# A change to a kernel

A Trainium2 kernel in raw Bass. Each change is traced through the code before it is run; then its result is given, and at the end why.

## The inputs

From the reference program:

~~~python
kernel_name = 'mk_perceiver_d1_seqx_r4_191c13'
~~~

The reference program's inputs, by name, type and shape:

~~~text
x: float32 [128, 32, 1024]
ctx_1024: float32 [128, 257, 256]
mask_SxS2_ff0: float32 [32, 257]
L0_attn_Lambda_ri: float32 [64, 2]
L0_attn_p_ri: float32 [64, 2]
L0_attn_q_ri: float32 [64, 2]
L0_attn_Vc_ri: float32 [64, 64, 2]
L0_attn_Ct_ri: float32 [1, 64, 2]
L0_attn_Bp: float32 [64, 1]
L0_attn_D: float32 [1]
L0_attn_log_step: float32 [1]
L0_ffn_A_w: float32 [512, 1024]
L0_ffn_B_w: float32 [1024, 512]
L0_ffn_Wq_w: float32 [16, 1024]
L0_ffn_keys: float32 [64, 16]
~~~

## The kernel

This version passes the check below. Parts that the changes do not touch are left out, as marked.

~~~python
import math
from contextlib import ExitStack
import numpy as np
import concourse.bass as bass
from concourse import mybir
F32 = mybir.dt.float32
F32R = mybir.dt.float32r
I32 = mybir.dt.int32
ALU = mybir.AluOpType
ACT = mybir.ActivationFunctionType
AX = mybir.AxisListType
BATCHES, SEQ, DIM = 128, 32, 1024
CTX_LEN, CTX_DIM = 257, 256
HEADS, GROUPS = 32, 8
REP = HEADS // GROUPS
HEAD_DIM = DIM // HEADS
P = 128
BPT = P // SEQ
TILES = BATCHES // BPT
# ... lines 20 to 23 left out
STEPS = BPT * GROUPS
PAIRS = STEPS // 2
PW = SW
EPS = 1e-5
STATES = 64
FREQ8 = DIM // P
EXPERTS, RANK, TOPK, ROUTER = 64, 8, 16, 16
BOTTLE = EXPERTS * RANK
ZW = BOTTLE + EXPERTS
ZB = ZW // 2
SCALING = 32 / TOPK
FC = DIM // P
BC = BOTTLE // P
STRIP = P + DIM
KPAD = 2 * P
MAX_FLOAT = 3.0e38
TABLES = [("ar", 0, 8), ("ai", 8, 16), ("br", 16, 24), ("bi", 24, 32), ("cos", 32, 160),
          ("sin", 160, 288), ("wr", 288, 352), ("wi", 352, 416)]
S4_B, S4_SPREAD, S4_HAT, S4_COL, S4_ROWS = 2, 20, 114, 120, 121
# ... lines 43 to 49 stand in the diff
    + [(21, "q", 0, "prep"), (22, "q", 1, "prep"), (23, "last", 0, "prep")]
    + [(5, "out", 0, "d1"), (6, "out", 1, "d1"), (15, "u", 0, "d1"), (16, "u", 1, "d1")]
    + [(30, "z", 0, "d1"), (31, "z", 1, "d1"), (17, "g", 0, "d2")],
    key=lambda c: c[0])
RING = 3
LOOP_END = TILES - 2
UNITS = FC + 2 * BC
PLACED = ((0, BPT - 1), (BPT - 1, BPT))
assert len(CHUNKS) % RING == 0
LATE = ("out", "u", "z")
def slot(kind, k):
    return next(i for i, c in enumerate(CHUNKS) if c[1:3] == (kind, k)) % RING
def tile_of(it, kind, k):
    if kind in ("q", "last") or (kind, k) == ("k", 0):
        return it + 1
    if kind in ("out", "u", "z") or (kind, k) == ("pair", PAIRS - 1):
        return it - 1
    return it - 2 if kind == "g" else it
def at(tile, per, k):
    return tile * per + k
def wait(eng, sem, value):
    if isinstance(value, int) and value <= 0:
        return
    eng.wait_ge(sem, value)
def wait_apart(eng, sem, value, passed):
    if isinstance(value, int) and value <= 0:
        return
    eng.wait_ge(sem, value)
    if not isinstance(value, int):
        eng.sem_inc(passed, 1)
def build(nc, io):
    ctx = ExitStack()
    with ctx:
        def sb(name, shape, dt=F32):
            return ctx.enter_context(nc.sbuf_tensor(name, shape, dt))
        def sem(name):
            return ctx.enter_context(nc.semaphore(name))
# ... lines 87 to 89 left out
        wa_hi = sb("wa_hi", [P, FC, ZW], F32R)
        wa_lo = sb("wa_lo", [P, FC, ZW], F32R)
        wb_hi = sb("wb_hi", [P, BC, DIM], F32R)
        wb_lo = sb("wb_lo", [P, BC, DIM], F32R)
        neg_mask = sb("neg_mask", [P, CTX_LEN])
        xq = sb("xq", [P, DIM])
# ... lines 96 to 109 left out
        xr = sb("xr", [P, DIM])
        vl = sb("vl", [P, CTX_DIM])
        tmp = sb("tmp", [P, DIM])
        x1 = sb("x1", [P, DIM])
        un = sb("un", [P, DIM])
        qn = un[:].rearrange("p (h r c) -> p h r c", h=HALVES, r=REP)
        ut_hi = sb("ut_hi", [P, FC, P], F32R)
        ut_lo = sb("ut_lo", [P, FC, P], F32R)
        x2 = sb("x2", [P, DIM])
        zg = sb("zg", [P, BOTTLE])
        mirror = zg[:, 2 * P:3 * P]
        zt_hi = sb("zt_hi", [P, BC, P], F32R)
        zt_lo = sb("zt_lo", [P, BC, P], F32R)
        lns = [sb(f"lns{j}", [P, 20]) for j in range(3)]
        sc = sb("sc", [P, 4, EXPERTS])
        top = sb("top", [P, 2, 8])
        gate = sc[:, 2, :]
        cxl = sc[0:BPT].rearrange("p a e -> p (a e)")
        rt = sb("rt", [P, 4])
# ... lines 129 to 134 left out
        kpad = nc.dram_tensor("kpad", [KPAD + DIM], F32, kind="Internal").ap()
# ... lines 136 to 139 left out
        qt_done = sem("qt_done")
# ... lines 141 to 154 left out
        pt_done = sem("pt_done")
        pc_done = sem("pc_done")
        pv_done = sem("pv_done")
        o_done = sem("o_done")
        pl_done = sem("pl_done")
        den_moved = [sem(f"den_moved{b}") for b in range(BPT)]
        xr_loaded = sem("xr_loaded")
        rd_step = sem("rd_step")
        tm_done = sem("tm_done")
        ot_done = sem("ot_done")
        oa_done = sem("oa_done")
        x1_done = sem("x1_done")
        u_ready = sem("u_ready")
        ut_done = sem("ut_done")
        uh_done = sem("uh_done")
        ul_done = sem("ul_done")
# ... lines 171 to 177 stand in the diff
        f_done = sem("f_done")
        route = sem("route")
        ge_done = sem("ge_done")
        zg_done = sem("zg_done")
        gt_done = sem("gt_done")
        gh_done = sem("gh_done")
        gl_done = sem("gl_done")
        b_done = sem("b_done")
        x3_done = sem("x3_done")
        out_stored = sem("out_stored")
        ln_step = [sem(f"ln_step{j}") for j in range(3)]
        passed_sp, passed_pe, passed_dve, passed_pool = (sem(f"passed_{e}") for e in ("sp", "pe", "dve", "pool"))
        c_loaded = sem("c_loaded")
        m_loaded = sem("m_loaded")
        a_loaded = sem("a_loaded")
        b_loaded = sem("b_loaded")
        kp_stored = sem("kp_stored")
        strip_loaded = sem("strip_loaded")
        su_pool = sem("su_pool")
        su_mask = sem("su_mask")
        su_step = sem("su_step")
        su_s4 = sem("su_s4")
        su_dft = sem("su_dft")
# ... lines 201 to 206 stand in the diff
        out_dram = io["out"].rearrange("b s f -> (b s) f")
        context = io["ctx_1024"]
        def rows(ap, tile):
            return ap[bass.ds(tile * P, P), :]
        def run(iteration):
            iteration(-1, att=False, prep=True, d1=False, d2=False)
            iteration(0, att=True, prep=True, d1=False, d2=False)
            iteration(1, att=True, prep=True, d1=True, d2=False)
            with fori(2, LOOP_END) as it:
                iteration(it, att=True, prep=True, d1=True, d2=True)
            iteration(LOOP_END, att=True, prep=True, d1=True, d2=True)
            iteration(TILES - 1, att=True, prep=False, d1=True, d2=True)
            iteration(TILES, att=False, prep=False, d1=True, d2=True)
            iteration(TILES + 1, att=False, prep=False, d1=False, d2=True)
        stage = pr[:].rearrange("p a g c -> p (a g c)")
        stage_a = stage[:, 0:BC * DIM].rearrange("p (n f) -> p n f", f=DIM)
        second = GROUPS * PW
        stages_b = [buf.rearrange("p (o n) -> p o n", n=P) for buf in (
            stage[:, second:second + DIM], stage[:, second + DIM:second + 2 * DIM],
            ots[:].rearrange("p h r b s -> p (h r b s)"), un[:, :])]
# ... lines 227 to 232 stand in the diff
            tab[name] = x2[:, a:b]
        o = TABLES[-1][2]
        lam, pp, qq, ct = (x2[:, o + 2 * STATES * j:o + 2 * STATES * (j + 1)]
                           .rearrange("p (n t) -> p t n", t=2) for j in range(4))
        small = xr
        vc_sb, bp_sb = small[0:STATES, 0:2 * STATES], small[0:STATES, 2 * STATES:3 * STATES]
        log_step, d_col = small[:, 192:193], small[:, 193:194]
        b_state = small[0:STATES, 194:196]
        inv_step = small[:, 196:197]
        ahat = small[:, 200:232]
        kcol = small[:, 232:240]
        krow = small[0:FREQ8, 240:368]
        ps_spread, ps_dft, ps_rows = ps_o[:, 0:2 * STATES], ps_d[:, 0, 0:2 * FREQ8], ps_d[0:FREQ8, 1, 0:P]
        ktl_high, ktl_low = (ktl[:, j, :, :].rearrange("p h b -> p (h b)") for j in range(2))
        fori = None
        block = ctx.enter_context(nc.Block())
        @block.sync
        def _(sp):
# ... lines 251 to 269 left out
            constant(wq_sb, io["L0_ffn_Wq_w"])
            constant(keys_sb, io["L0_ffn_keys"])
            def load_a():
                sp.dma_start(stage_a, io["L0_ffn_A_w"].rearrange("(n p) f -> p n f", p=P)).then_inc(a_loaded, 16)
# ... lines 274 to 278 left out
            def store_kernel():
                sp.wait_ge(su_s4, S4_ROWS)
                sp.dma_start(kpad[KPAD:KPAD + DIM].rearrange("(a b) -> a b", b=P), krow).then_inc(kp_stored, 16)
# ... lines 282 to 289 left out
            def place_q(tile, j):
                b0, b1 = PLACED[j]
                wait_apart(sp, ql_done, at(tile, 2, 2), passed_sp)
                wait_apart(sp, s_done, at(tile, STEPS, GROUPS * b1 - STEPS), passed_sp)
# ... lines 294 to 319 left out
            def load_last(it, d2):
                wait_apart(sp, lt_done, at(it, 1, 1), passed_sp)
                if d2:
# ... lines 323 to 325 left out
            def iteration(it, att, prep, d1, d2):
                if not att and prep:
                    load_x(0)
                    load_last(it, d2)
# ... lines 330 to 337 left out
                for b in range(1, BPT):
                    if att:
# ... lines 340 to 343 left out
                        if prep and b == 2:
                            load_last(it, d2)
# ... lines 346 to 356 left out
                    if att and prep and b < BPT - 1:
                        load_context(it + 1, b - 1)
                if att and prep:
                    place_q(it + 1, 0)
                if prep:
                    place_k(it + 1, 0)
                if prep and not (isinstance(it, int) and it >= LOOP_END):
                    load_x(it + 2)
                if att and not d1:
                    load_strip()
                    sp.dma_start(xr[:], rows(x_rows, 0)).then_inc(xr_loaded, 16)
                if prep and not att:
                    sp.wait_ge(su_pe, BLOCKS + FC - 1)
                    load_b(0)
                    load_b(1)
                if att and prep:
                    load_context(it + 1, 2)
                if d2:
                    wait_apart(sp, x3_done, at(it, 2, -2), passed_sp)
                    sp.dma_start(rows(out_dram, it - 2), tmp[:]).then_inc(out_stored, 16)
            run(iteration)
            sp.wait_ge(out_stored, 16 * TILES)
        @block.tensor
        def _(pe):
            nonlocal fori
# ... lines 382 to 388 stand in the diff
                    pe.wait_ge(su_split, SPLIT_BLOCKS + j - 2)
                c, h = (j, 0) if j < FC else divmod(j - FC, 2)
                for k in range(4):
                    source = stage_a[:, k, c * P:(c + 1) * P] if j < FC else stages_b[c][:, 4 * h + k, :]
                    mm = pe.transpose(ps_d[:, j % 2, k * P:(k + 1) * P], source, ident[:, :])
                mm.then_inc(su_pe, 1)
            def keys_transpose():
                pe.wait_ge(c_loaded, 16 * 11)
# ... lines 397 to 402 stand in the diff
                mm.then_inc(su_pe, 1)
            def spread_b():
                pe.wait_ge(su_s4, S4_B)
                for t in range(2):
                    mm = pe.matmul(ps_spread[:, t * STATES:(t + 1) * STATES],
                                   b_state[:, t:t + 1].broadcast_to([STATES, P]),
                                   ident[0:STATES, 0:STATES], start=True, stop=True)
                mm.then_inc(su_dft, 1)
            def dft_product():
                pe.wait_ge(su_s4, S4_HAT)
                pe.wait_ge(su_split, SPLIT_BLOCKS + UNITS - 1)
                pe.matmul(ps_dft, tab["cos"], ahat[:, 0:16], start=True, stop=False, skip_group_check=True)
                pe.matmul(ps_dft, tab["sin"], ahat[:, 16:32], start=False, stop=True,
                          skip_group_check=True).then_inc(su_dft, 1)
            def kernel_rows():
                pe.wait_ge(su_s4, S4_COL)
# ... lines 419 to 426 left out
            free = [None] * RING
            def transposes(blocks, kind, k, tile, done, used):
                bank_k = slot(kind, k)
                if free[bank_k]:
                    wait(pe, *free[bank_k])
                for j, source in enumerate(blocks):
                    mm = pe.transpose(ps_r[bank_k][:, j * P:(j + 1) * P], source, ident[:, :])
                mm.then_inc(done, 1)
                free[bank_k] = used
            def q_chunk(tile, h):
                wait(pe, xq_used, at(tile, 2, 2))
                transposes([qn[:, h, r, :] for r in range(REP)], "q", h, tile, qt_done,
                           (ql_done, at(tile, 2, h + 1)))
            def last_chunk(tile):
                wait(pe, cxl_loaded, at(tile, 16, 16))
                bank_k = slot("last", 0)
                if free[bank_k]:
                    wait_apart(pe, free[bank_k][0], free[bank_k][1], passed_pe)
# ... lines 445 to 448 left out
                free[bank_k] = ll_done, at(tile, 1, 1)
# ... lines 450 to 453 left out
            def scores(it, n):
# ... lines 455 to 458 left out
                wait(pe, ms_done, at(it, STEPS, n - 1))
# ... lines 460 to 464 left out
            def pair_chunk(it, m):
                wait(pe, e_done, at(it, STEPS, 2 * m + 2))
# ... lines 467 to 469 left out
            def attend(it, hh):
                b, h = hh // 2, hh % 2
                wait(pe, pc_done, at(it, PAIRS, 2 * hh + 2))
                if isinstance(it, int) and it == 0 and hh == 0:
                    pe.wait_ge(su_s4, S4_SPREAD)
                if h == 0:
                    wait(pe, o_done, at(it, BPT, b))
                for j in range(TBLK):
                    for q in range(GPH):
                        g = GPH * h + q
                        mm = pe.matmul(ps_o[HEAD_DIM * q:HEAD_DIM * (q + 1), h * P:(h + 1) * P],
                                       cx[:, b, j, g * HEAD_DIM:(g + 1) * HEAD_DIM],
                                       pts[:, (2 * hh + q // 2) % 4, (2 * (q % 2) + j) * P:(2 * (q % 2) + j + 1) * P],
                                       start=(j == 0), stop=(j == TBLK - 1), skip_group_check=True)
                mm.then_inc(pv_done, 1)
            def out_chunk(tile, h):
# ... lines 486 to 495 stand in the diff
                           (gl_done, at(tile, 1, 1)))
            conv = [(k, c, min(max(c * P - 512 * k, 0), 256)) for k in range(2) for c in range(4 * k + 4)]
            def convolve(tile, k0, k1):
                for k, c, o0 in conv[k0:k1]:
                    if c == 0:
                        wait(pe, ul_done, at(tile, 2, k + 1))
                        wait(pe, zg_done, at(tile, 2, 0))
                        if isinstance(tile, int) and tile == 0:
                            pe.wait_ge(su_split, SPLIT_BLOCKS + UNITS + 2)
                    s0, w = P + 512 * k + o0 - c * P, 512 - o0
                    for j, (u, s) in enumerate(((ut_hi, strip_hi), (ut_hi, strip_lo), (ut_lo, strip_hi))):
                        mm = pe.matmul(ps_d[:, k, o0:512], u[:, c, :], s[:, s0:s0 + w],
                                       start=(c == 0 and j == 0), stop=(c == 4 * k + 3 and j == 2),
                                       skip_group_check=True)
                    if c == 4 * k + 3:
                        mm.then_inc(y_done, 1)
            def experts(tile, k, c0, c1):
                if c0 == 0:
                    wait(pe, zl_done, at(tile, 2, 2))
                    wait(pe, x3_done, at(tile, 2, 0))
                for c in range(c0, c1):
                    for j, (u, w) in enumerate(((ut_hi, wa_hi), (ut_hi, wa_lo), (ut_lo, wa_hi))):
                        mm = pe.matmul(ps_d[:, k, 0:ZB], u[:, c, :], w[:, c, k * ZB:(k + 1) * ZB],
                                       start=(c == 0 and j == 0), stop=(c == FC - 1 and j == 2))
                if c1 == FC:
                    mm.then_inc(f_done, 1)
            def expand(tile, k, c0, c1, d1):
                if c0 == 0:
                    wait(pe, gl_done, at(tile, 1, 1))
                    if d1:
                        wait(pe, x2_done, at(tile, 2, 2 + k + 1))
                for c in range(c0, c1):
                    for j, (u, w) in enumerate(((zt_hi, wb_hi), (zt_hi, wb_lo), (zt_lo, wb_hi))):
                        mm = pe.matmul(ps_d[:, k, :], u[:, c, :], w[:, c, k * 512:(k + 1) * 512],
                                       start=(c == 0 and j == 0), stop=(c == BC - 1 and j == 2))
                if c1 == BC:
                    mm.then_inc(b_done, 1)
            def chunk(it, kind, k):
                tile = tile_of(it, kind, k)
                if kind == "pair":
                    pair_chunk(tile, k)
                elif kind == "k":
                    k_chunk(tile, k)
                elif kind == "q":
                    q_chunk(tile, k)
                elif kind == "last":
                    last_chunk(tile)
# ... lines 543 to 551 stand in the diff
                            9: (0, 0, 1), 10: (0, 1, 2), 12: (0, 2, 4), 13: (0, 4, 6), 14: (0, 6, 8)}
            conv_steps = {17: (0, 2), 18: (2, 4), 19: (4, 5), 20: (5, 6), 21: (6, 7), 22: (7, 9),
                          23: (9, 10), 24: (10, 12)}
            def iteration(it, att, prep, d1, d2):
                has = {"att": att, "prep": prep, "d1": d1, "d2": d2}
                if not isinstance(it, int):
                    free[slot("z", 0)] = zl_done, at(it, 2, -3)
                    free[slot("z", 1)] = zl_done, at(it, 2, -2)
                    free[slot("pair", PAIRS - 2)] = pc_done, at(it, PAIRS, -1)
                if not att and prep:
                    spread_b()
                if att and not d1:
                    pe.wait_ge(su_split, 1)
                for n in range(STEPS):
                    if att:
                        scores(it, n)
                    if not att and prep:
                        if n == 12:
                            keys_transpose()
                        elif n == 14:
                            router_product()
                        elif n >= STEPS - FC:
                            weight_block(n - (STEPS - FC))
                    if att and not d1:
                        if n < UNITS - FC:
                            weight_block(FC + n)
                        elif n == 18:
                            dft_product()
                        elif n == 21:
                            kernel_rows()
                    if att and d1 and not d2:
                        if n in (1, 2, 4):
                            strip_part((1, 2, 4).index(n))
                    for when, kind, k, stage in CHUNKS:
                        if when == n and has[stage] and kind not in LATE:
                            chunk(it, kind, k)
                    if att and n >= 7 and n % 4 == 3:
                        attend(it, (n - 7) // 4)
                    if d2 and n in expert_steps:
# ... lines 591 to 595 left out
                    if d2 and n in (25, 26, 28, 29):
                        k = (n - 25) // 3
                        expand(it - 2, k, 2 * (n - 25 - 3 * k), 2 * (n - 24 - 3 * k), d1)
                    for when, kind, k, stage in CHUNKS:
                        if when == n and has[stage] and kind in LATE:
                            chunk(it, kind, k)
                if not isinstance(it, int):
                    last = LOOP_END - 1
                    free[slot("z", 0)] = zl_done, at(last, 2, -1)
                    free[slot("z", 1)] = zl_done, at(last, 2, 0)
                    free[slot("pair", PAIRS - 2)] = pc_done, at(last, PAIRS, PAIRS - 1)
            run(iteration)
        @block.scalar
        def _(act):
            nonlocal fori
            fori = act.Fori
            def copy(out, in_, scale=1.0):
                return act.activation(out, in_, ACT.Copy, scale=scale)
            def weight_high(j):
                act.wait_ge(su_pe, BLOCKS + j)
                if j < FC:
                    copy(wa_hi[:, j, 0:BOTTLE], ps_d[:, j % 2, :]).then_inc(su_act, 1)
                else:
                    c, h = divmod(j - FC, 2)
                    copy(wb_hi[:, c, h * 512:(h + 1) * 512], ps_d[:, j % 2, :], SCALING).then_inc(su_act, 1)
            def keys_copy():
                act.wait_ge(su_pe, KEYS)
                copy(keyt_sb, ps_s[0][0:ROUTER, 0:EXPERTS]).then_inc(su_act, 1)
# ... lines 624 to 631 left out
            act.activation(log_step, log_step, ACT.Exp).then_inc(su_step, 1)
            def exp(it, n):
                b, g = n // GROUPS, n % GROUPS
                wait(act, ms_done, at(it, STEPS, n + 1))
                if g == 0:
# ... lines 637 to 639 left out
                    if isinstance(it, int) and it == 0:
                        act.wait_ge(su_pe, BLOCKS + (UNITS if b else FC) - 1)
                act.activation(pr[:, b % 2, g, 0:CTX_LEN], ms[:, n % 2, 0:CTX_LEN], ACT.Exp,
                               bias=negmax[:, n % 4:n % 4 + 1], scale=-1.0,
                               accum_out=den[:, b, g:g + 1]).then_inc(e_done, 1)
            def k_high(tile, b):
                wait(act, kt_done, at(tile, BPT, b + 1))
                wait(act, s_done, at(tile, STEPS, GROUPS * (b - 1)))
# ... lines 648 to 650 left out
            def q_high(tile, h):
                wait(act, qt_done, at(tile, 2, h + 1))
# ... lines 653 to 663 left out
            def output(it, b):
                wait(act, pv_done, at(it, 2 * BPT, 2 * b + 2))
                wait(act, ot_done, at(it, 2, 0))
                copy(ots[:, :, :, b, :], ps_o[:, 0:2 * P].rearrange("p (h r s) -> p h r s", h=HALVES, r=REP)).then_inc(o_done, 1)
            def norm_high(tile, kind, h, ready, free, done):
                wait(act, ready, at(tile, 2, h + 1))
                wait(act, *free)
                copy(ut_hi[:, 4 * h:4 * h + 4, :], ps_r[slot(kind, h)][:].rearrange("p (c t) -> p c t", c=4)).then_inc(done, 1)
            def gated_high(tile):
                wait(act, gt_done, at(tile, 1, 1))
                wait(act, b_done, at(tile, 2, 0))
                copy(zt_hi[:, :, :], ps_r[slot("g", 0)][:].rearrange("p (c t) -> p c t", c=BC)).then_inc(gh_done, 1)
            def keep_residual(tile, h):
                wait(act, x2_done, at(tile, 2, h + 1))
                wait(act, x3_done, at(tile, 2, h - 1))
                cols = slice(h * 512, (h + 1) * 512)
# ... lines 680 to 686 stand in the diff
                        output(it - 1, BPT - 1)
# ... lines 688 to 695 stand in the diff
                            weight_high(n - (STEPS - FC))
                    if att and not d1 and n < UNITS - FC:
                        weight_high(FC + n)
                    if att and d1 and not d2 and n in (1, 2, 4):
                        strip_high((1, 2, 4).index(n))
                    if d1 and n == 1:
                        pair_copy(it - 1, PAIRS - 1)
                    if att and n >= 3 and n % 2 == 1:
                        pair_copy(it, (n - 3) // 2)
                    if att and n == 2:
                        k_high(it, 1)
                    if d2 and n == 5:
                        keep_residual(it - 2, 1)
                    if d2 and n == 11:
                        router_exp(it - 2)
                    if att and n == 10:
# ... lines 712 to 714 left out
                    if d1 and n in (15, 16):
                        norm_high(it - 1, "u", n - 15, ut_done, (f_done, at(it, 2, -2)), uh_done)
                    if att and n == 19:
                        k_high(it, 3)
                    if prep and n == 23:
                        last_high(it + 1)
                    if d2 and n == 17:
                        gated_high(it - 2)
                    if prep and n in (21, 22):
                        q_high(it + 1, n - 21)
                    if prep and n == 25:
# ... lines 726 to 728 left out
                    if d1 and n in (30, 31):
                        norm_high(it - 1, "z", n - 30, zt_done, (y_done, at(it, 2, 0)), zh_done)
            run(iteration)
        @block.gpsimd
        def _(pool):
# ... lines 734 to 748 left out
            def last_column(tile, b):
                wait_apart(pool, ll_done, at(tile, 1, 1), passed_pool)
                wait_apart(pool, s_done, at(tile, STEPS, GROUPS * (b - 1)), passed_pool)
# ... lines 752 to 755 left out
            def last_probs(it, b):
                wait_apart(pool, e_done, at(it, STEPS, GROUPS * (b + 1)), passed_pool)
# ... lines 758 to 773 left out
            def iteration(it, att, prep, d1, d2):
# ... lines 775 to 784 left out
                if prep:
# ... lines 786 to 790 left out
        def _(dve):
            nonlocal fori
            fori = dve.Fori
            def split(lo, source, hi, done):
                return dve.tensor_tensor(lo, source, hi.bitcast(F32), ALU.subtract).then_inc(done, 1)
            dve.wait_ge(m_loaded, 16 * REP)
            dve.tensor_scalar(neg_mask[:, 0:2 * P].rearrange("p (j t) -> p j t", j=TBLK),
                              mask_raw[:, 0:2 * P].rearrange("p (t j) -> p j t", j=TBLK),
                              -1.0, None, ALU.mult).then_inc(su_mask, 1)
            dve.tensor_scalar(neg_mask[:, 2 * P:CTX_LEN], mask_raw[:, 2 * P:CTX_LEN], -1.0, None,
                              ALU.mult).then_inc(su_mask, 1)
            def weight_low(j):
                dve.wait_ge(su_act, BLOCKS + j)
                if j < FC:
                    split(wa_lo[:, j, 0:BOTTLE], ps_d[:, j % 2, :], wa_hi[:, j, 0:BOTTLE], su_split)
                else:
                    c, h = divmod(j - FC, 2)
                    cols = slice(h * 512, (h + 1) * 512)
# ... lines 809 to 814 stand in the diff
                      wa_hi[:, :, BOTTLE:ZW], su_split)
            def strip_low_part(j):
                _, a, b, bank = strip_parts[j]
                dve.wait_ge(su_act, BLOCKS + UNITS + j)
                split(strip_lo[:, a:b], ps_d[:, bank, 0:b - a], strip_hi[:, a:b], su_split)
            link = [0]
            def linked():
                wait(dve, su_s4, link[0])
                return dve
            def chain(instruction):
                link[0] += 1
                instruction.then_inc(su_s4, 1)
            def tt(out, a, b, op):
                chain(linked().tensor_tensor(out, a, b, op))
            def s4_kernel():
                dve.wait_ge(c_loaded, 16 * 11)
                work = [w.rearrange("p (a b) -> p a b", b=STATES)
                        for t in (x1, tmp) for w in (t[:, 0:512], t[:, 512:1024])]
# ... lines 833 to 854 left out
                tt(w0, w1, w0, ALU.subtract)
# ... lines 856 to 861 left out
                tt(di, over_states(gi), w0, ALU.subtract)
# ... lines 863 to 878 left out
                for k, (a, b) in enumerate(((ct, bst), (ct, pp), (qq, bst), (qq, pp))):
# ... lines 880 to 885 left out
                    tt(vi, vi, v2, ALU.subtract)
# ... lines 887 to 896 left out
                    tt(w0, w0, w1, ALU.subtract)
# ... lines 898 to 900 left out
                def cmul(o, a, b):
# ... lines 902 to 904 left out
                    tt(c8[:, o, :], c8[:, o, :], t, ALU.subtract)
# ... lines 906 to 930 left out
                tt(fr, s[0][0], fr, ALU.subtract)
                tt(fi, s[0][1], fi, ALU.subtract)
                for j, (v, sign) in enumerate(((fr, 1.0), (fi, 1.0), (fi, -1.0), (fr, 1.0))):
                    chain(linked().tensor_scalar(ahat[:, 8 * j:8 * j + 8], v, sign * 2.0 / DIM, None, ALU.mult))
# ... lines 935 to 942 left out
                tt(k0, k0, k1, ALU.subtract)
# ... lines 944 to 955 left out
            def maximum(it, n):
                wait(dve, s_done, at(it, STEPS, n + 1))
                wait_apart(dve, e_done, at(it, STEPS, n - 1), passed_dve)
# ... lines 959 to 974 left out
            def norm_low(tile, kind, h, ready, done):
                wait(dve, ready, at(tile, 2, h + 1))
                split(ut_lo[:, 4 * h:4 * h + 4, :], ps_r[slot(kind, h)][:].rearrange("p (c t) -> p c t", c=4),
                      ut_hi[:, 4 * h:4 * h + 4, :], done)
            def gated_low(tile):
                wait(dve, gh_done, at(tile, 1, 1))
                split(zt_lo[:, :, :], ps_r[slot("g", 0)][:].rearrange("p (c t) -> p c t", c=BC), zt_hi[:, :, :], gl_done)
            def norm_step(j, tile, source, k):
                st, ln = lns[j], ln_step[j]
                minus_half, y, a = st[:, 14:15], st[:, 15:16], st[:, 16:17]
                if k >= 2:
                    wait_apart(dve, ln, at(tile, LN_STEPS + (j == 0), k), passed_dve)
                if k < 2:
                    i = dve.bn_stats(st[:, 6 * k:6 * k + 6], source[:, k * 512:(k + 1) * 512])
                elif k == 2:
                    i = dve.bn_aggr(st[:, 12:14], st[:, 0:12])
                elif k == 3:
                    i = dve.tensor_scalar(minus_half, st[:, 13:14], EPS, -0.5, ALU.add, ALU.mult)
                elif k == 4:
                    i = dve.tensor_scalar(y.bitcast(I32), minus_half.bitcast(I32), -0.5, RSQRT_SEED,
                                          ALU.mult, ALU.add)
                elif k == LN_STEPS:
                    i = dve.tensor_scalar(y, y, -HEAD_DIM ** -0.5, None, ALU.mult)
                elif k % 2 == 1:
                    i = dve.scalar_tensor_tensor(out=a, in0=y, scalar=minus_half, in1=y, op0=ALU.mult, op1=ALU.mult)
                else:
                    i = dve.scalar_tensor_tensor(out=y, in0=a, scalar=1.5, in1=y, op0=ALU.add, op1=ALU.mult)
                i.then_inc(ln, 1)
            def q_norm_step(tile, k):
                if k == 0:
                    wait(dve, x_loaded, at(tile, 16, 16))
                norm_step(0, tile, xq, k)
            def q_norm(tile):
                wait(dve, ln_step[0], at(tile, LN_STEPS + 1, LN_STEPS + 1))
                wait(dve, qt_done, at(tile, 2, 0))
                wait(dve, ut_done, at(tile, 2, -2))
                for h in range(HALVES):
# ... lines 1012 to 1022 stand in the diff
                wait(dve, tm_done, at(tile, 4, 0))
                dve.reciprocal(rden, rden).then_inc(rd_step, 1)
                wait(dve, rd_step, at(tile, 2, 1))
                dve.tensor_tensor(pn, pn, rden, ALU.mult).then_inc(rd_step, 1)
# ... lines 1027 to 1032 stand in the diff
                                  ps_r[slot("out", h)][:].rearrange("p (r g d) -> p g r d", r=REP, g=GPH), r,
                                  ALU.mult).then_inc(oa_done, 1)
            def first_residual(tile, h):
                wait(dve, oa_done, at(tile, 2, h + 1))
                wait(dve, tm_done, at(tile, 4, 2 * h + 2))
                cols = slice(h * 512, (h + 1) * 512)
                dve.tensor_tensor(x1[:, cols], x1[:, cols], tmp[:, cols], ALU.add).then_inc(x1_done, 1)
            def second_residual(tile, h):
                wait(dve, y_done, at(tile, 2, h + 1))
                cols = slice(h * 512, (h + 1) * 512)
                dve.tensor_tensor(x1[:, cols], ps_d[:, h, :], x1[:, cols], ALU.add).then_inc(x2_done, 1)
            def third_residual(tile, h):
                wait(dve, b_done, at(tile, 2, h + 1))
                wait(dve, xc_done, at(tile, 2, h + 1))
                wait(dve, out_stored, at(tile, 16, 0))
                cols = slice(h * 512, (h + 1) * 512)
                dve.tensor_tensor(tmp[:, cols], ps_d[:, h, :], x2[:, cols], ALU.add).then_inc(x3_done, 1)
# ... lines 1050 to 1055 stand in the diff
                    wait_apart(dve, ge_done, at(tile, 1, 1), passed_dve)
# ... lines 1057 to 1063 stand in the diff
                    lambda: dve.tensor_tensor(sc[:, 1, :], sc[:, 2, :], sc[:, 0, :], ALU.not_equal),
# ... lines 1065 to 1070 stand in the diff
                wait(dve, f_done, at(tile, 2, 2 - k))
                wait(dve, gt_done, at(tile, 1, 0))
                n0, n1 = (ZB, BOTTLE) if k else (0, ZB)
                e0, e1 = n0 // RANK, n1 // RANK
                dve.scalar_tensor_tensor(
                    out=zg[:, n0:n1].rearrange("p (e r) -> p e r", r=RANK),
                    in0=ps_d[:, k, 0:n1 - n0].rearrange("p (e r) -> p e r", r=RANK), scalar=rt[:, 2:3],
                    in1=gate[:, e0:e1].unsqueeze(2).broadcast_to([P, e1 - e0, RANK]),
# ... lines 1079 to 1085 stand in the diff
                    dve.wait_ge(kp_stored, 16)
                    dve.wait_ge(su_mask, 2)
                for n in range(STEPS):
                    if att:
                        maximum(it, n)
                    if prep and not d1:
# ... lines 1092 to 1098 stand in the diff
                    if att and not d1:
                        if n <= UNITS - FC:
                            weight_low(FC + n - 1)
                        elif n in (17, 19, 22):
                            s4_until({17: S4_HAT, 19: S4_COL, 22: S4_ROWS}[n])
                    if att and d1 and not d2:
                        if n in (2, 3, 5):
                            strip_low_part((2, 3, 5).index(n))
                    if d2 and n == 0:
                        norm_low(it - 2, "z", 1, zh_done, zl_done)
                    if att and n == 3:
                        k_low(it, 1)
                    if d1 and n == 4:
                        normalisers(it - 1)
                    if d1 and n in (6, 7):
                        out_half(it - 1, n - 6)
                    if d1 and n in (7, 8):
                        first_residual(it - 1, n - 7)
                    if att and n == 12:
                        k_low(it, 2)
                    for step in ur_steps.get(n, "").split():
                        k = int(step[1:])
                        if step[0] == "u" and d1:
                            if k < 2:
                                wait(dve, x1_done, at(it, 2, k - 1))
                            norm_step(1, it - 1, x1, k)
# ... lines 1125 to 1131 stand in the diff
                    if d1 and n in (16, 17):
                        norm_low(it - 1, "u", n - 16, uh_done, ul_done)
                    if prep and n in q_steps:
                        for k in range(*q_steps[n]):
                            q_norm_step(it + 1, k)
                    if d2 and n == 18:
                        gated_low(it - 2)
                    if prep and n == 19:
                        q_norm(it + 1)
                    if d1 and n == 19:
                        second_residual(it - 1, 0)
                    if att and n == 21:
                        k_low(it, 3)
                    if prep and n in (22, 23):
                        q_low(it + 1, n - 22)
                    if prep and n == 24:
                        last_low(it + 1)
                    if d1 and n == 25:
                        second_residual(it - 1, 1)
                    if prep and n == 26:
                        k_low(it + 1, 0)
                    if d2 and n == 27:
                        third_residual(it - 2, 0)
                    if d1 and n in z_steps:
                        if n in (21, 25):
# ... lines 1157 to 1164 stand in the diff
                        norm_low(it - 1, "z", 0, zh_done, zl_done)
            run(iteration)
def tables():
    w = np.exp(-2j * np.pi * (FREQ8 * np.arange(P)[:, None] + np.arange(FREQ8)[None, :]) / DIM)
    dft = np.exp(2j * np.pi * np.outer(np.arange(P), np.arange(P)) / P)
    j = np.arange(P)[:, None, None] + P * np.arange(FREQ8)[None, :, None]
    tw = np.exp(2j * np.pi * j * np.arange(FREQ8)[None, None, :] / DIM).reshape(P, -1)
    a, b = 1 - w, 1 + w
    parts = [a.real, a.imag, b.real, b.imag, dft.real, dft.imag, tw.real, tw.imag]
    return np.ascontiguousarray(np.concatenate(parts, axis=1), dtype=np.float32)
INPUTS = ["x", "ctx_1024", "mask_SxS2_ff0", "L0_attn_Lambda_ri", "L0_attn_p_ri", "L0_attn_q_ri",
          "L0_attn_Vc_ri", "L0_attn_Ct_ri", "L0_attn_Bp", "L0_attn_D", "L0_attn_log_step",
          "L0_ffn_A_w", "L0_ffn_B_w", "L0_ffn_Wq_w", "L0_ffn_keys"]
def kernel(**inputs):
    import concourse.bacc as bacc
    from concourse.bass_utils import run_bass_kernel_spmd
    nc = bacc.Bacc("TRN2", target_bir_lowering=False, num_devices=1)
    arrays, io = {}, {}
    for name in INPUTS + ["tables"]:
        a = tables() if name == "tables" else np.ascontiguousarray(inputs[name])
        arrays[f"in_{name}"] = a
        io[name] = nc.dram_tensor(f"in_{name}", a.shape, mybir.dt.from_np(a.dtype), kind="ExternalInput").ap()
    io["out"] = nc.dram_tensor("out_x", (BATCHES, SEQ, DIM), F32, kind="ExternalOutput").ap()
# ... lines 1188 to 1190 left out
~~~

## The check

Each version is built for the chip and then run in the instruction-level simulator with its race detector on. The run must end, and the outputs must be finite and agree with the reference within bounds. A version can fail by a data race, a semaphore race, a deadlock, NaN or inf, wrong values, a read of memory that it has not written, or a refusal by the build. The simulator fills memory that was never written with NaN and refuses most reads of bytes that still belong to an earlier tile.

## Change 1, to the kernel above

~~~diff
--- before.py
+++ after.py
@@ -43,7 +43,7 @@
 RSQRT_SEED = float(0x5F3759DF - 2 ** 22 - 2 ** 30)
 NEWTON = 3
 LN_STEPS = 5 + 2 * NEWTON
-ROUTE_STEPS = 9
+ROUTE_STEPS = 10
 CHUNKS = sorted(
     [(2 * m + 3, "pair", m, "att") for m in range(PAIRS - 1)] + [(1, "pair", PAIRS - 1, "d1")]
     + [(n, "k", b, "att") for b, n in ((1, 2), (2, 10), (3, 19))] + [(25, "k", 0, "prep")]
@@ -171,7 +171,6 @@
         y_done = sem("y_done")
         x2_done = sem("x2_done")
         xc_done = sem("xc_done")
-        z_ready = sem("z_ready")
         zt_done = sem("zt_done")
         zh_done = sem("zh_done")
         zl_done = sem("zl_done")
@@ -201,6 +200,8 @@
         su_pe = sem("su_pe")
         su_act = sem("su_act")
         su_split = sem("su_split")
+        su_mean = sem("su_mean")
+        su_centre = sem("su_centre")
         KEYS, ROUTED, BLOCKS = 1, 2, 3
         SPLIT_BLOCKS = 2
         x_rows = io["x"].rearrange("b s f -> (b s) f")
@@ -227,6 +228,7 @@
         strip_parts = ((x2[:, 0:512], 0, 512, 0), (x2[:, 512:1024], 512, 1024, 1), (zg[:, 3 * P:4 * P], 1024, STRIP, 0))
         mask_raw, zero_row = ms[:, 0, 0:CTX_LEN], ms[0:1, 1, 0:KPAD]
         wq_sb = pts[0:ROUTER].rearrange("p a c -> p (a c)")[:, 0:DIM]
+        row_mean = top[:].rearrange("p a e -> p (a e)")
         keys_sb, keyt_sb = zg[0:EXPERTS, 0:ROUTER], zg[0:ROUTER, EXPERTS:2 * EXPERTS]
         tab = {}
         for name, a, b in TABLES:
@@ -382,7 +384,7 @@
             fori = pe.Fori
             def weight_block(j):
                 if j == 0:
-                    pe.wait_ge(a_loaded, 16)
+                    pe.wait_ge(su_centre, 1 + BC)
                 if j == FC:
                     pe.wait_ge(b_loaded, 16 * BC)
                 if j >= 2:
@@ -397,6 +399,7 @@
                 pe.transpose(ps_s[0][0:ROUTER, 0:EXPERTS], keys_sb, ident[0:EXPERTS, 0:EXPERTS]).then_inc(su_pe, 1)
             def router_product():
                 pe.wait_ge(su_act, KEYS)
+                pe.wait_ge(su_centre, 1)
                 for c in range(FC):
                     mm = pe.matmul(ps_s[1][:, c * EXPERTS:(c + 1) * EXPERTS], wq_sb[:, c * P:(c + 1) * P],
                                    keyt_sb, start=True, stop=True)
@@ -486,10 +489,14 @@
                 wait(pe, o_done, at(tile, BPT, BPT))
                 transposes([ots[:, h, r, :, :].rearrange("p b s -> p (b s)") for r in range(REP)],
                            "out", h, tile, ot_done, (oa_done, at(tile, 2, h + 1)))
-            def norm_chunk(tile, kind, h, ready, done, used):
-                wait(pe, ready, at(tile, 1, 1))
+            def u_chunk(tile, h):
+                wait(pe, u_ready, at(tile, 1, 1))
                 transposes([un[:, (4 * h + j) * P:(4 * h + j + 1) * P] for j in range(4)],
-                           kind, h, tile, done, (used, at(tile, 2, h + 1)))
+                           "u", h, tile, ut_done, (ul_done, at(tile, 2, h + 1)))
+            def z_chunk(tile, h):
+                wait(pe, x2_done, at(tile, 2, h + 1))
+                transposes([x1[:, (4 * h + j) * P:(4 * h + j + 1) * P] for j in range(4)],
+                           "z", h, tile, zt_done, (zl_done, at(tile, 2, h + 1)))
             def gated_chunk(tile):
                 wait(pe, zg_done, at(tile, 2, 2))
                 transposes([zg[:, j * P:(j + 1) * P] for j in range(BC)], "g", 0, tile, gt_done,
@@ -543,9 +550,9 @@
                 elif kind == "out":
                     out_chunk(tile, k)
                 elif kind == "u":
-                    norm_chunk(tile, "u", k, u_ready, ut_done, ul_done)
+                    u_chunk(tile, k)
                 elif kind == "z":
-                    norm_chunk(tile, "z", k, z_ready, zt_done, zl_done)
+                    z_chunk(tile, k)
                 else:
                     gated_chunk(tile)
             expert_steps = {2: (1, 0, 2), 4: (1, 2, 4), 5: (1, 4, 5), 6: (1, 5, 6), 7: (1, 6, 7), 8: (1, 7, 8),
@@ -680,7 +687,16 @@
                 copy(x2[:, cols], x1[:, cols]).then_inc(xc_done, 1)
             def router_exp(tile):
                 wait(act, route, at(tile, ROUTE_STEPS, 3))
-                act.activation(sc[:, 3, :], sc[:, 0, :], ACT.Exp, bias=rt[:, 0:1]).then_inc(ge_done, 1)
+                act.activation(sc[:, 3, :], sc[:, 0, :], ACT.Exp, bias=rt[:, 0:1],
+                               scale=lns[2][:, 15:16]).then_inc(ge_done, 1)
+            def query_mean():
+                act.activation(wq_sb, wq_sb, ACT.Copy, scale=1.0 / DIM,
+                               accum_out=row_mean[0:ROUTER, BC:BC + 1]).then_inc(su_mean, 1)
+            def weight_means():
+                act.wait_ge(a_loaded, 16)
+                for k in range(BC):
+                    act.activation(stage_a[:, k, :], stage_a[:, k, :], ACT.Copy, scale=1.0 / DIM,
+                                   accum_out=row_mean[:, k:k + 1]).then_inc(su_mean, 1)
             def iteration(it, att, prep, d1, d2):
                 for n in range(STEPS):
                     if d1 and n == 3:
@@ -688,8 +704,12 @@
                     if att:
                         exp(it, n)
                     if not att and prep:
-                        if n == 12:
+                        if n == 11:
+                            query_mean()
+                        elif n == 12:
                             keys_copy()
+                        elif n == STEPS - FC - 1:
+                            weight_means()
                         elif n == 14:
                             router_high()
                         elif n >= STEPS - FC:
@@ -809,6 +829,15 @@
                     dve.scalar_tensor_tensor(out=wb_lo[:, c, cols], in0=ps_d[:, j % 2, :], scalar=SCALING,
                                              in1=wb_hi[:, c, cols].bitcast(F32), op0=ALU.mult,
                                              op1=ALU.subtract).then_inc(su_split, 1)
+            def query_centre():
+                dve.wait_ge(su_mean, 1)
+                dve.tensor_scalar(wq_sb, wq_sb, float(DIM), row_mean[0:ROUTER, BC:BC + 1], ALU.mult,
+                                  ALU.subtract).then_inc(su_centre, 1)
+            def weight_centre():
+                for k in range(BC):
+                    dve.wait_ge(su_mean, 2 + k)
+                    dve.tensor_scalar(stage_a[:, k, :], stage_a[:, k, :], float(DIM), row_mean[:, k:k + 1], ALU.mult,
+                                      ALU.subtract).then_inc(su_centre, 1)
             def router_low():
                 dve.wait_ge(su_act, ROUTED)
                 split(wa_lo[:, :, BOTTLE:ZW], ps_s[1][:, :].rearrange("p (c e) -> p c e", e=EXPERTS),
@@ -1012,11 +1041,11 @@
                     dve.tensor_scalar(qn[:, h, :, :].rearrange("p r (g d) -> p g r d", g=GPH),
                                       xq[:, h * 512:(h + 1) * 512].rearrange("p (g r d) -> p g r d", g=GPH, r=REP),
                                       lns[0][:, 12:13], lns[0][:, 15:16], ALU.subtract, ALU.mult).then_inc(xq_used, 1)
-            def row_norm(j, tile, ready, free):
-                wait(dve, ln_step[j], at(tile, LN_STEPS, LN_STEPS))
+            def row_norm(tile, free):
+                wait(dve, ln_step[1], at(tile, LN_STEPS, LN_STEPS))
                 wait(dve, *free)
-                dve.tensor_scalar(un[:, :], x1[:, :], lns[j][:, 12:13], lns[j][:, 15:16],
-                                  ALU.subtract, ALU.mult).then_inc(ready, 1)
+                dve.tensor_scalar(un[:, :], x1[:, :], lns[1][:, 12:13], lns[1][:, 15:16],
+                                  ALU.subtract, ALU.mult).then_inc(u_ready, 1)
             def normalisers(tile):
                 for b in range(BPT):
                     wait(dve, den_moved[b], at(tile, 64, 64))
@@ -1027,6 +1056,7 @@
             def out_half(tile, h):
                 wait(dve, ot_done, at(tile, 2, h + 1))
                 wait(dve, xc_done, at(tile, 2, 0))
+                wait(dve, zt_done, at(tile, 2, 0))
                 shape = [P, GPH, REP, HEAD_DIM]
                 r = rden[:, :, h * GPH:(h + 1) * GPH].rearrange("p r g -> p g r").unsqueeze(3).broadcast_to(shape)
                 dve.tensor_tensor(x1[:, h * 512:(h + 1) * 512].rearrange("p (g r d) -> p g r d", g=GPH, r=REP),
@@ -1050,6 +1080,7 @@
             def route_step(tile, k):
                 if k == 0:
                     wait_apart(dve, f_done, at(tile, 2, 1), passed_dve)
+                    wait_apart(dve, ln_step[2], at(tile, LN_STEPS, LN_STEPS), passed_dve)
                 else:
                     wait_apart(dve, route, at(tile, ROUTE_STEPS, k), passed_dve)
                 if k == 6:
@@ -1057,7 +1088,7 @@
                 (
                     lambda: dve.tensor_copy(sc[:, 0, :], ps_d[:, 1, BOTTLE - ZB:ZB]),
                     lambda: dve.max(top[:, 0, :], sc[:, 0, :]),
-                    lambda: dve.tensor_scalar(rt[:, 0:1], top[:, 0, 0:1], -1.0, None, ALU.mult),
+                    lambda: dve.tensor_scalar(rt[:, 0:1], top[:, 0, 0:1], -1.0, lns[2][:, 15:16], ALU.mult, ALU.mult),
                     lambda: dve.match_replace(sc[:, 1, :], top[:, 0, :], sc[:, 0, :], -MAX_FLOAT),
                     lambda: dve.max(top[:, 1, :], sc[:, 1, :]),
                     lambda: dve.match_replace(sc[:, 2, :], top[:, 1, :], sc[:, 1, :], -MAX_FLOAT),
@@ -1065,6 +1096,7 @@
                     lambda: dve.tensor_tensor_reduce(gate, sc[:, 1, :], sc[:, 3, :], 1.0, 0.0,
                                                      ALU.mult, ALU.add, rt[:, 1:2]),
                     lambda: dve.reciprocal(rt[:, 2:3], rt[:, 1:2]),
+                    lambda: dve.tensor_tensor(rt[:, 2:3], rt[:, 2:3], lns[2][:, 15:16], ALU.mult),
                 )[k]().then_inc(route, 1)
             def gated(tile, k):
                 wait(dve, route, at(tile, ROUTE_STEPS, ROUTE_STEPS))
@@ -1079,7 +1111,7 @@
                     op0=ALU.mult, op1=ALU.mult).then_inc(zg_done, 1)
             q_steps = {1: (0, 1), 2: (1, 2), 15: (2, 4), 16: (4, 7), 17: (7, 10), 18: (10, LN_STEPS + 1)}
             ur_steps = {8: "u0", 9: "u1 r0", 10: "r1 u2 r2 u3", 11: "u4 r3 u5 r4 u6", 12: "u7 r5 u8",
-                        13: "u9 r6 u10 r7", 14: "r8"}
+                        13: "u9 r6 u10 r7", 14: "r8 r9"}
             z_steps = {21: (0, 1), 25: (1, 2), 26: (2, 4), 27: (4, 7), 28: (7, LN_STEPS)}
             def iteration(it, att, prep, d1, d2):
                 if att and not d1:
@@ -1092,7 +1124,11 @@
                         if link[0] < S4_HAT and (att or n >= 12):
                             next(s4)
                     if not att and prep:
-                        if n == 15:
+                        if n == 12:
+                            query_centre()
+                        elif n == STEPS - FC:
+                            weight_centre()
+                        elif n == 15:
                             router_low()
                         elif n > STEPS - FC:
                             weight_low(n - (STEPS - FC) - 1)
@@ -1125,7 +1161,7 @@
                         if step[0] == "r" and d2:
                             route_step(it - 2, k)
                     if d1 and n == 14:
-                        row_norm(1, it - 1, u_ready, (zt_done, at(it, 2, -2)) if d2 else (qt_done, at(it, 2, 2)))
+                        row_norm(it - 1, (qt_done, at(it, 2, 2)))
                     if d2 and n == 15:
                         gated(it - 2, 1)
                         gated(it - 2, 0)
@@ -1157,8 +1193,6 @@
                             wait(dve, x2_done, at(it, 2, -1 if n == 21 else 0))
                         for k in range(*z_steps[n]):
                             norm_step(2, it - 1, x1, k)
-                    if d1 and n == 29:
-                        row_norm(2, it - 1, z_ready, (qt_done, at(it, 2, 4)) if prep else (ut_done, at(it, 2, 0)))
                     if d2 and n == 30:
                         third_residual(it - 2, 1)
                     if d1 and n == 31:
~~~

### Trace

1. Hunks in order.
- ROUTE_STEPS goes 9 to 10.
- Semaphore `z_ready` is dropped; `su_mean` and `su_centre` are added.
- `row_mean` is a 16-column view of `top`.
- `weight_block(0)` waits `su_centre` 1 + BC instead of `a_loaded`; `router_product` also waits `su_centre` 1.
- `norm_chunk` splits into `u_chunk` (reads `un`) and `z_chunk` (reads `x1`, waits `x2_done`); the `chunk` calls follow.
- `router_exp` gains `scale=lns[2][:, 15:16]`.
- ACT gets `query_mean` and `weight_means` at n = 11 and 23; DVE gets `query_centre` and `weight_centre` at n = 12 and 24.
- `row_norm` serves only u.
- `out_half` also waits `zt_done`.
- `route_step` waits `ln_step[2]`, scales `rt[:, 0:1]`, and has a tenth step; `ur_steps` gets `r9`.
- The n = 14 `row_norm` waits `qt_done` at(it, 2, 2) unconditionally; the n = 29 one is removed.

2. Algebra. Each row of A and Wq has its mean over DIM removed, so the product with raw `x1` equals the product with `x1` minus its mean. The missing factor is 1/std, held in `lns[2][:, 15:16]`. It is positive, so the top-k choice in `sc` is unchanged. The exponent becomes y·score − y·max, and `rt[:, 2:3]` becomes y/sum. `gated` multiplies by `rt[:, 2:3]` and the gate, both linear. The Newton steps `(a + 1.5) * y` with a = −0.5(var+eps)y² give 1/std. The values agree.

3. Setup centring. `query_mean` writes wq/1024 in place and its accumulator gives the mean in column 4 (BC = 512/128 = 4); `su_mean` = 1. DVE at n = 12 waits 1, forms wq·1 − mean, and `su_centre` = 1. PE at n = 14 waits for that, so `router_product` reads centred rows. `weight_means` at n = 32 − 8 − 1 = 23 waits `a_loaded` and makes `su_mean` 2 to 5; DVE at n = 24 waits 2 + k for k = 0..3 and makes `su_centre` 5; PE `weight_block(0)` at n = 24 waits 1 + 4 = 5. ACT's `weight_high(0)` comes after its means, so no cycle forms. The `elif` chain keeps n = 12, 15, 24 and n > 24 apart. Whether ACT has waited for the `wq_sb` load before n = 11 lies in lines 624 to 631, which are left out; the printed `log_step` activation there also reads a constant load. Scaling by 1024 is a power of two, so nothing is lost.

4. `row_mean` aliases `top`. Does anyone use `top` in setup? The printed users are route steps, which run from iteration 2. The setup means are consumed before `weight_block(0)`, long before. That overlap is harmless.

5. Lifetime of `lns[2]`. In iteration it, tile it−1's y is written at n = 27 and 28 (steps 4 to 10). In iteration it+1 it is read by DVE steps r2 and r9 and by ACT at n = 11. Step r0 waits `ln_step[2]` at(tile, 11, 11), all eleven steps; ACT waits `route` 3, which follows that on DVE. The next write of column 15 is k = 4 at n = 27, behind `ge_done` taken at r6 and behind `gated`'s wait for all ten routes. Write and reads are ordered both ways.

6. Lifetime of `x1`. PE's z chunks read it at n = 30 and 31 after `x2_done` 2·tile + h + 1. The next writer is `out_half` at n = 6 of the following iteration, which now waits `zt_done` at(tile, 2, 0), meaning both z transposes of all earlier tiles. ACT's copy of `x1` is covered by `xc_done`, and the mean's reads, on DVE itself, by its own `ln_step` waits before. The new wait line settles the anti-dependence.

7. Removed `z_ready`. Its waiter (`norm_chunk`) and its producer (`row_norm(2, ...)`) both go. No printed use remains.

8. Lifetime of `un`. Apart from setup's staging of B through `stages_b`, writers are now `q_norm` (n = 19, tile it+1) and `row_norm` (n = 14, tile it−1). `q_norm` waits `ut_done` at(it+1, 2, −2) = 2·it, the u transposes of tiles 0..it−1, so that side is ordered. The other side is the changed wait:
`row_norm(it - 1, (qt_done, at(it, 2, 2)))`.
Does the count exist in every iteration with d1? TILES = 128/4 = 32. `qt_done` rises by one in `transposes` (`mm.then_inc(done, 1)`), twice per tile, from chunks (21, "q", 0, "prep") and (22, "q", 1, "prep") with tile it + 1.
- it = 1: the wait is for 4. Prep in it = −1 and 0 gave tiles 0 and 1, so 4. Met.
- it = 16: the wait is for 34. Tiles 0..16 gave 34. Met.
- it = 31 (`TILES - 1`, prep False): the wait is for 64. Prep ran in it = −1..30, 32 iterations, so 64. Met exactly.
- it = 32: `iteration(TILES, att=False, prep=False, d1=True, d2=True)`. `if d1 and n == 14` is taken and the wait is for 2·32 + 2 = 66.

9. Can 66 ever come? Iterations 31, 32 and 33 have prep False, and the PE loop tests `has[stage]`, so no q chunk runs there. There is no tile 32. The other printed waits, `q_high`'s at(tile, 2, h+1) and `q_norm`'s at(tile, 2, 0), fit two per tile, so the final value is 64. `wait` does no clamping: it calls `eng.wait_ge(sem, value)` for any positive value. Before the change this iteration had d2 True and waited on `zt_done`; the `qt_done` branch was reached only with d2 False, in it = 1.

10. Consequence. DVE stops at n = 14 of iteration 32, before `u_ready` for tile 31. PE's `u_chunk` then waits for `u_ready` 32 without end, and SP's final `sp.wait_ge(out_stored, 16 * TILES)` never holds. No engine can supply the missing increments.

11. Remaining checks. `route` counts: `at(tile, ROUTE_STEPS, ...)` uses 10 throughout, and r8 and r9 at n = 14 precede `gated` at n = 15. The pointer scalars `[P, 1]` in `tensor_scalar` and as the activation scale are fp32 in SBUF, and the Trainium skill's ScalarE page allows a per-partition scale. No race showed earlier in the run.

12. Weighing. The setup, aliasing and reuse paths close on printed waits, apart from the unseen constant-load wait. The wait for `qt_done` 66 against a total of 64 is certain on every schedule, in the drain iteration it = 32. The forecast is a hang on the vector engine's queue near the end of the run.

Verdict before the run: it deadlocks (chance of passing: 3 in 100).

### Result

The version deadlocked.

~~~text
DeadlockException: Deadlock detected!
simulate(): machine quiescent with 6 timeline(s) still parked — deadlock:
  The program has branches, so an instruction said to be still to come may never run.
  Core 0: DVE is stuck at I-6593 (TensorScalarPtr, kernel.py:1047): qt_done (Sem107) is 64 and must be >= 66. Everything found on this core that adds to it has run; PE I-2459 (Matmult, kernel.py:436) is the last in program order.
  Core 0: PL is stuck at I-6700 (EventSemaphore, just after kernel.py:793): barrier_Pool_Activation_PE_DVE_SP_gather (Sem96) is 0 and must be >= 4. SP I-6697 (Drain, just after kernel.py:378) would add 1, but comes 3 instructions after I-651, where SP is stuck; 3 more instructions would add to it.
  Core 0: ACT is stuck at I-4458 (EventSemaphore, just before kernel.py:620): ut_done (Sem139) is 62 and must be >= 63. PE I-3153 (Matmult, kernel.py:436) would add 1, but comes 4 instructions after I-3149, where PE is stuck; 1 more instruction would add to it.
  Core 0: SP is stuck at I-651 (DMACopy, kernel.py:378): x3_done (Sem156) is 60 and must be >= 62. DVE I-6623 (TensorTensor, kernel.py:1079) would add 1, but comes 15 instructions after I-6593, where DVE is stuck; 3 more instructions would add to it.
  Core 0: PE is stuck at I-3149 (EventSemaphore, just before kernel.py:436): u_ready (Sem138) is 31 and must be >= 32. DVE I-6593 (TensorScalarPtr, kernel.py:1047) would add 1, but DVE is stuck at it.
~~~

## Trying a fix

Step 9 of the trace already found this fault. The message's DVE wait at I-6593, `qt_done` 64 against 66, is its `row_norm` wait at it = 32, and PE's `u_ready` 31 against 32 follows from it. Tile 32 has no q chunks. The last readers of `un` there are tile 30's u transposes, so `ut_done` 62 is the count to wait for.

~~~diff
--- before.py
+++ after.py
@@ -1162,5 +1162,5 @@
                             route_step(it - 2, k)
                     if d1 and n == 14:
-                        row_norm(it - 1, (qt_done, at(it, 2, 2)))
+                        row_norm(it - 1, (qt_done, at(it, 2, 2)) if att else (ut_done, at(it, 2, -2)))
                     if d2 and n == 15:
                         gated(it - 2, 1)
~~~

With `att` true, for it = 1 to 31, the wait stays as it ran. At it = 32 it becomes `ut_done` 62, the count the message shows as reached, and it orders the write of `un` after the transposes of tile 30. The u, convolution and z work of tile 31 can then finish. The remaining risk is a race or wrong values that the deadlock hid in the last two iterations or in the final comparison; the counts printed there all close. Chance of passing: 92 in 100.

The patched version passed the check.

The run confirms that tile 31 drains and that the outputs agree; the patched version was not run on a chip. The patch cures the fault, and no part of the change or overlap is lost. `ut_done` 62 adds no order: DVE's `norm_low` for tile 30 already waited for `uh_done`, which ACT raised after its own wait on `ut_done`. The printed code shows no other wait that needs mending.

## Why change 1 failed

The deciding rule is the code's own arithmetic: a `wait_ge` must ask for a count that its producer reaches, and a producer behind `has["prep"]` stops counting when prep ends. Before the change the wait used `zt_done` whenever d2 held, so the `qt_done` form ran at it = 1 alone, for 4. A chip would hang too: the Trainium skill's page on debugging hangs names unsatisfiable semaphore waits as a cause.

The trace in hindsight. The forecast was right. Steps 8 and 9 decided it, and both hold: they ran the wait out to it = 32 and compared it with the total that the q chunks reach. Step 10's chain matches the run as well; the message shows SP parked two waits earlier, at `x3_done` 62.

Step 3 left one doubt on left-out lines, whether ACT waits for the `wq_sb` load before `query_mean`. The patched version leaves that code alone and passed, which settles the doubt for the simulator only. It also keeps the centring and aliasing that steps 2 to 7 went through.

To carry over. When a change adds a wait, or lets one run in more iterations, evaluate its target in each kind of iteration where it now runs, the drain included. Compare it with the count that its producer can have reached by then, above all where another stage flag gates that producer.
